# A change to a kernel

A Trainium2 kernel in raw Bass. Each change is traced through the code before it is run; then its result is given, and at the end why.

## The inputs

From the reference program:

~~~python
kernel_name = 'mk_prb_d4_jaxref_r8_2caa55'
~~~

The reference program's inputs, by name, type and shape:

~~~text
L0_attn_x: float32 [1, 2048, 128]
L0_attn_ln_g: float32 [128]
L0_attn_ln_b: float32 [128]
L0_attn_W_in: float32 [128, 512]
L0_attn_conv_w: float32 [256, 4]
L0_attn_conv_b: float32 [256]
L0_attn_W_x: float32 [256, 40]
L0_attn_W_dt: float32 [8, 256]
L0_attn_b_dt: float32 [256]
L0_attn_A_log: float32 [256, 16]
L0_attn_Dskip: float32 [256]
L0_attn_W_out: float32 [256, 128]
L0_ffn_w_gate: float32 [352, 128]
L0_ffn_w_up: float32 [352, 128]
L0_ffn_w_down: float32 [128, 352]
L1_attn_Wq: float32 [128, 128]
L1_attn_bq: float32 [128]
L1_attn_Wk: float32 [128, 128]
L1_attn_bk: float32 [128]
L1_attn_Wv: float32 [128, 128]
L1_attn_bv: float32 [128]
L1_attn_Wa: float32 [128, 1]
L1_attn_ba: float32 [1]
L1_attn_Wb: float32 [128, 1]
L1_attn_bb: float32 [1]
L1_attn_Wg: float32 [128, 128]
L1_attn_bg: float32 [128]
L1_attn_Wo: float32 [128, 128]
L1_attn_bo: float32 [128]
L1_ffn_router_w: float32 [8, 128]
L1_ffn_W1: float32 [8, 128, 512]
L1_ffn_b1: float32 [8, 512]
L1_ffn_W2: float32 [8, 512, 128]
L1_ffn_b2: float32 [8, 128]
L2_attn_Wq: float32 [128, 128]
L2_attn_bq: float32 [128]
L2_attn_Wk: float32 [128, 128]
L2_attn_bk: float32 [128]
L2_attn_Wv: float32 [128, 128]
L2_attn_bv: float32 [128]
L2_ffn_w_gate: int32 [384, 128]
L2_ffn_w_up: int32 [384, 128]
L2_ffn_w_down: int32 [128, 384]
L3_attn_Wq: float32 [128, 128]
L3_attn_bq: float32 [128]
L3_attn_Wk: float32 [128, 128]
L3_attn_bk: float32 [128]
L3_attn_Wv: float32 [128, 128]
L3_attn_bv: float32 [128]
L3_attn_Wo: float32 [128, 128]
L3_attn_bo: float32 [128]
L3_attn_m: float32 [16]
L3_ffn_w_gate: int32 [384, 128]
L3_ffn_w_up: int32 [384, 128]
L3_ffn_w_down: int32 [128, 384]
~~~

## The kernel

This version passes the check below. Parts that the changes do not touch are left out, as marked.

~~~python
import numpy as np
import concourse.bass as bass
from concourse import mybir
from contextlib import ExitStack
F32 = mybir.dt.float32
BF16 = mybir.dt.bfloat16
I32 = mybir.dt.int32
U32 = mybir.dt.uint32
ALU = mybir.AluOpType
ACT = mybir.ActivationFunctionType
AX = mybir.AxisListType
P = 128
T = 2048
TILES = T // P
BLK = 512
NBLK = T // BLK
TPB = BLK // P
LN_EPS = 1e-5
class Phase:
# ... lines 20 to 27 left out
    def sb(self, name, shape, dt=F32):
        return self.stack.enter_context(self.nc.sbuf_tensor(f"{self.name}_{name}", shape, dt))
    def sem(self, name):
        handle = self.nc.alloc_semaphore(f"{self.name}_{name}")
        Phase.semaphores.append(handle)
        return handle
# ... lines 34 to 39 left out
def blk(b):
    return bass.ts(b, BLK)
def layer_norm_phase(nc, S, name, add, out_f, pad, src=None, dst_t=None, gain=None, plus=False, arrived=None, also=None):
# ... lines 43 to 54 left out
                def _(pool):
                    also.gpsimd(pool)
                @block.sync
                def _(sp):
                    also.sync(sp)
# ... lines 60 to 123 left out
    def __init__(self, nc, S, ph, bank_turn, fetch=None):
        self.nc, self.S, self.bank_turn, self.fetch, self.add = nc, S, bank_turn, fetch, S.chained
# ... lines 126 to 200 left out
        self.nc, self.S, self.W, self.layers, self.banks = nc, S, W, layers, banks
        self.raw = ph.sb("raw", [P, len(layers), 3, HT, P], I32)
        self.wf = ph.sb("wf", [P, len(layers), 3, HT, P])
        self.loaded, self.cast, self.turned, self.copied = (ph.sem(n) for n in ("w_loaded", "w_cast", "w_turned", "w_copied"))
# ... lines 205 to 231 left out
            def _(sp):
                weights.sync(sp)
            @block.vector
            def _(dve):
                weights.vector(dve)
            @block.tensor
            def _(pe):
                weights.tensor(pe)
            @block.scalar
            def _(act):
                weights.scalar(act)
class IntFfn:
    def __init__(self, nc, S, layer, ph, banks, dst):
        self.nc, self.S, self.dst = nc, S, dst
        self.gate, self.up, self.out = banks
# ... lines 247 to 249 left out
        self.gate_done, self.up_done, self.silu_done, self.hid_done, self.down_done, self.stored = (
            ph.sem(n) for n in ("gate_done", "up_done", "silu_done", "hid_done", "down_done", "ffn_stored"))
    def tensor(self, pe, n):
# ... lines 253 to 256 left out
        self.nc.tensor.matmul(self.gate[:, :], self.wguT[:, 0, bass.ts(f, P)], x, start=True, stop=True).then_inc(self.gate_done, 1)
# ... lines 258 to 267 left out
    def scalar(self, act, n):
# ... lines 269 to 271 left out
        self.nc.scalar.activation(self.sg[n % 2][:, :], self.gate[:, :], ACT.Silu).then_inc(self.silu_done, 1)
# ... lines 273 to 279 left out
    def vector_out(self, dve, b):
        dve.wait_ge(self.down_done, b + 1)
        self.nc.vector.tensor_copy(self.dst[:, blk(b)], self.out[:, :]).then_inc(self.stored, 1)
DI, DS, DC, DR = 256, 16, 4, 8
JT = DI // P
# ... lines 285 to 290 left out
def fp4_quantize(nc, dve, src, dst, tmp, done, n0):
    amax, scale, inv, a, c = tmp
    n = n0
    def step(ins):
        nonlocal n
        n = n + 1
        ins.then_inc(done, 1)
        dve.wait_ge(done, n)
    wide = lambda s: s.unsqueeze(2).broadcast_to(list(src.shape))
    step(nc.vector.tensor_reduce(amax, src, AX.X, ALU.max, apply_absolute_value=True))
# ... lines 301 to 307 left out
    nc.vector.tensor_tensor(dst, a, wide(scale), ALU.mult).then_inc(done, 1)
    return n + 1
def fp4_scale(nc, dve, src, tmp, steps, ready, n):
    amax, scale, inv, a, c = tmp
    wide = lambda v: v.unsqueeze(2).broadcast_to(list(src.shape))
# ... lines 313 to 321 left out
def fp4_round(nc, pool, tmp, steps, ready, n):
    amax, scale, inv, a, c = tmp
    nc.gpsimd.tensor_tensor(a, a, c, ALU.add).then_inc(steps, 1)
    pool.wait_ge(steps, 2 * n + 1)
    nc.gpsimd.tensor_tensor(a, a, c, ALU.subtract).then_inc(steps, 1)
    pool.wait_ge(steps, 2 * n + 2)
    nc.gpsimd.tensor_tensor(a, a, scale.unsqueeze(2).broadcast_to(list(a.shape)), ALU.mult).then_inc(ready, 1)
def layer0_phases(nc, S, W):
    with Phase(nc, "l0") as big:
        XM = big.sb("XM", [P, DC - 1 + T])
        UC = big.sb("UC", [P, JT, T])
# ... lines 333 to 351 stand in the diff
        g_col, b_col = cols[:, 0:1], cols[:, 1:2]
        conv_b = [cols[:, 2 + j:3 + j] for j in range(JT)]
# ... lines 354 to 366 stand in the diff
                def load(dst, src):
                    sp.dma_start(dst, src).then_inc(loaded, 16)
                for i, w in enumerate(("ln_g", "ln_b")):
                    sp.dma_start(cols[:, i:i + 1], W["L0_attn_" + w].rearrange("(p a) -> p a", a=1)).then_inc(ln_loaded, 16)
                sp.wait_ge(zeroed, 2)
                for i, w in enumerate(("w_gate", "w_up")):
                    src = W["L0_ffn_" + w]
                    load(wraw[:, 3 * i * P:(3 * i + 2) * P].rearrange("p (f d) -> p f d", f=2),
                         src[0:2 * P, :].rearrange("(f p) d -> p f d", p=P))
                    load(wraw[0:FF0 - 2 * P, (3 * i + 2) * P:(3 * i + 3) * P], src[2 * P:FF0, :])
# ... lines 377 to 379 left out
                load(wx[:, :, :], W["L0_attn_W_x"].rearrange("(j p) c -> p j c", p=P))
                load(wdt[:, :], W["L0_attn_W_dt"])
                load(wout[:, :, :], W["L0_attn_W_out"].rearrange("(j p) c -> p j c", p=P))
                load(alog[:, :, :], W["L0_attn_A_log"].rearrange("(j p) s -> p j s", p=P))
                for i, w in enumerate(("conv_b", "b_dt", "Dskip")):
# ... lines 385 to 387 left out
                sp.wait_ge(ln_loaded, 32)
            @staticmethod
            def gpsimd(pool):
                nc.gpsimd.memset(wraw[96:P, 2 * P:3 * P], 0.0).then_inc(zeroed, 1)
# ... lines 392 to 408 stand in the diff
            cw_wide, expd, prepared = (ph.sem(n) for n in ("cw_wide", "expd", "prepared"))
            with ph.block() as block:
                @block.scalar
                def _(act):
                    nc.scalar.activation(alog[:, :, :], alog[:, :, :], ACT.Exp).then_inc(expd, 1)
                @block.tensor
                def _(pe):
                    for h in range(2):
                        last = nc.tensor.matmul(S.bank[h][:, :], S.ones[0:1, :], cw[0:1, h * BLK:(h + 1) * BLK],
                                                start=True, stop=True)
                    last.then_inc(cw_wide, 1)
                @block.vector
                def _(dve):
                    dve.wait_ge(cw_wide, 1)
                    for k in range(DC):
# ... lines 424 to 443 stand in the diff
            quant, turned = ph.sem("quant"), ph.sem("turned")
            nq = TPB * P // Q16
            xq = lambda b: S.TMPT[:, bass.ts(b, TPB), :].rearrange("p k (n q) -> p (k n) q", q=Q16)
            small = [[ph.sb(f"x{n}{i}", [P, nq]) for n in ("am", "sc", "in")] for i in range(2)]
# ... lines 448 to 457 stand in the diff
                        pool.wait_ge(x_scaled, b + 1)
                        fp4_round(nc, pool, tx(b), x_round, xq_ready, b)
                        if b:
                            pool.wait_ge(dt_ready, b)
                            nc.gpsimd.tensor_tensor(DTU[:, :, blk(b - 1)], DT[:, :, blk(b - 1)], UC[:, :, blk(b - 1)], ALU.mult)
                @block.tensor
                def _(pe):
                    def conv(b, j):
                        if b:
                            pe.wait_ge(uz_free, 4 * b)
                        for k in range(DC):
                            last = nc.tensor.matmul(S.bank[j][:, :], wins[:, k, j * P:(j + 1) * P],
                                                    XM[:, b * BLK + k:b * BLK + k + BLK], start=(k == 0), stop=(k == DC - 1))
                        last.then_inc(uz_done, 1)
                    for j in range(JT):
                        conv(0, j)
                    for b in range(NBLK):
                        for j in range(JT):
                            nc.tensor.matmul(S.bank[2 + j][:, :], win[:, DI + j * P:DI + (j + 1) * P],
# ... lines 477 to 502 stand in the diff
                            n = min(P, FF0 - f * P)
                            last = nc.tensor.transpose(S.bank[2 + i][:, f * P:f * P + P],
                                                       wraw[:, (3 * i + f) * P:(3 * i + f + 1) * P], S.ident[:, :])
                        last.then_inc(turned, 1)
                    for f in range(FT0):
                        n = min(P, FF0 - f * P)
                        last = nc.tensor.transpose(S.bank[4][0:n, f * P:(f + 1) * P], down[:, f * P:f * P + n], S.ident[:, :])
                    last.then_inc(turned, 1)
                @block.scalar
                def _(act):
                    def silu_u(b, j):
                        act.wait_ge(uz_done, 4 * b + j + 1)
                        nc.scalar.activation(UC[:, j, blk(b)], S.bank[j][:, :], ACT.Silu, bias=conv_b[j]).then_inc(uz_free, 1)
                    silu_u(0, 0)
                    silu_u(0, 1)
                    for b in range(NBLK):
                        for j in range(JT):
# ... lines 520 to 526 stand in the diff
                        if b:
                            act.wait_ge(dt_ready, b)
                        nc.scalar.activation(ey[:, :, :], xd[:, :, :], ACT.Exp).then_inc(ex_done, 1)
                        if b + 1 < NBLK:
                            silu_u(b + 1, 1)
                        act.wait_ge(ex_done, b + 1)
                        nc.scalar.activation(lny[:, :, :], ey[:, :, :], ACT.Ln, bias=S.one_col[:, 0:1]).then_inc(ln_done, 1)
                    for i in range(2):
                        act.wait_ge(turned, i + 1)
                        nc.scalar.activation(wgT[:, i, :], S.bank[2 + i][:, 0:FF0], ACT.Copy)
                    act.wait_ge(turned, 3)
                    nc.scalar.activation(wdT[:, 0:2, :], S.bank[4][:, 0:2 * P].rearrange("p (f d) -> p f d", f=2), ACT.Copy)
                    nc.scalar.activation(wdT[0:96, 2, :], S.bank[4][0:96, 2 * P:3 * P], ACT.Copy)
                @block.vector
                def _(dve):
                    def x_part(b):
                        if b >= 2:
                            dve.wait_ge(xq_ready, b - 1)
                        fp4_scale(nc, dve, S.XNT[:, bass.ts(b, TPB), :].rearrange("p k (n q) -> p (k n) q", q=Q16), tx(b), x_steps, x_scaled, b)
                    x_part(0)
# ... lines 547 to 565 stand in the diff
                        last.then_inc(clipped, 1)
                        if b + 1 < NBLK:
                            x_part(b + 1)
                        dve.wait_ge(ex_done, b + 1)
                        nc.vector.tensor_scalar(ser[:, :, :], ey[:, :, :], 1.0 / 3.0, -0.5, ALU.mult, ALU.add).then_inc(series, 1)
                        dve.wait_ge(series, 4 * b + 1)
                        nc.vector.tensor_tensor(ser[:, :, :], ser[:, :, :], ey[:, :, :], ALU.mult).then_inc(series, 1)
                        dve.wait_ge(series, 4 * b + 2)
                        nc.vector.scalar_tensor_tensor(ser[:, :, :], ser[:, :, :], 1.0, ey[:, :, :], ALU.add, ALU.mult).then_inc(series, 1)
                        dve.wait_ge(series, 4 * b + 3)
                        dve.wait_ge(ln_done, b + 1)
                        nc.vector.scalar_tensor_tensor(ser[:, :, :], lny[:, :, :], DT_SMALL, ser[:, :, :], ALU.add, ALU.min).then_inc(series, 1)
                        dve.wait_ge(series, 4 * b + 4)
                        for j in range(JT):
                            last = nc.vector.scalar_tensor_tensor(DT[:, j, blk(b)], S.bank[6 + j][:, :], b_dt[j], ser[:, j, :], ALU.add, ALU.max)
                        last.then_inc(dt_ready, 1)
# ... lines 582 to 711 stand in the diff
            nh = UT * FF0 // Q16
            small = [[ph.sb(f"h{n}{i}", [P, nh]) for n in ("am", "sc", "in")] for i in range(SETS)]
            wide_ = [[ph.sb(f"h{n}{i}", [P, nh, Q16]) for n in ("a", "c")] for i in range(SETS)]
            th = lambda u: [v[:, :] for v in small[u % SETS]] + [v[:, :, :] for v in wide_[u % SETS]]
            xqT = DT[:, 0, :]
# ... lines 717 to 719 left out
            (x_turned, xqT_ready, gu_done, silu_done, hid_done, h_steps, h_scaled, h_round, hq_ready, h_turned, hqT_ready, out_done,
             out_ready) = (
                ph.sem(n) for n in ("x_turned", "xqT_ready", "gu_done", "silu_done", "hid_done", "h_steps", "h_scaled", "h_round", "hq_ready",
                                    "h_turned", "hqT_ready", "out_done", "out_ready"))
            BG, BT, BX, BO = S.bank[0:4], S.bank[4:6], S.bank[6], S.bank[7]
            unit = lambda u: slice(u * UW, (u + 1) * UW)
            bt = lambda f: BT[f // 2][:, (f % 2) * UW:(f % 2 + 1) * UW]
            with ph.block() as block:
# ... lines 728 to 746 left out
                def _(pool):
                    for u in range(NU):
                        pool.wait_ge(h_scaled, u + 1)
                        fp4_round(nc, pool, th(u), h_round, hq_ready, u)
                @block.tensor
                def _(pe):
# ... lines 753 to 767 left out
                    def turn(u):
# ... lines 769 to 797 left out
                def _(act):
                    def silus(u):
                        b = u * UT // TPB
                        if u * UT % TPB == 0:
                            act.wait_ge(x_turned, b + 1)
                            nc.scalar.activation(xqT[:, blk(b)], BX[:, :], ACT.Copy).then_inc(xqT_ready, 1)
# ... lines 804 to 832 left out
CAP = -(-T * 5 // (NE * 4))
NORM_EPS = 1e-12
SLOTS = (NE - 1) * CAP
# ... lines 836 to 838 left out
def layer1_phases(nc, S, W):
    with Phase(nc, "l1") as big:
# ... lines 841 to 843 left out
        row = lambda w: w.rearrange("(a p) -> a p", a=1)
        with Phase(nc, "l1at") as att:
# ... lines 846 to 850 left out
            with Phase(nc, "l1p") as ph:
# ... lines 852 to 858 left out
                    ph.sem(n) for n in ("loaded", "zeroed", "rw_turned", "w_ready", "wide", "bwide_ready", "kv_done", "biased",
                                        "qg_done", "qg_ready"))
                LOADS = 13
                class Meanwhile:
# ... lines 863 to 878 left out
                    def gpsimd(pool):
# ... lines 880 to 883 left out
                        nc.gpsimd.affine_select(out=upto[:, :], in_=upto[:, :], compare_op=ALU.is_ge, fill=0.0, base=0,
                                                pattern=[[1, P]], channel_multiplier=-1).then_inc(made, 1)
# ... lines 886 to 888 left out
                        for l in range(LEVELS):
# ... lines 890 to 893 left out
                            for base, cm, st in ((0, 1, -2 * s), (s - 1, -1, 2 * s)):
                                n += 1
                                pool.wait_ge(made, n)
                                nc.gpsimd.affine_select(out=both, in_=both, compare_op=ALU.is_ge, fill=0.0, base=base,
                                                        pattern=[[st, P // (2 * s)], [0, 2 * s]], channel_multiplier=cm).then_inc(made, 1)
# ... lines 899 to 919 left out
                    def _(act):
                        for n in range(2 * NBLK):
                            i, b = divmod(n, NBLK)
                            act.wait_ge(qg_done, n + 1)
                            nc.scalar.activation((QT, GT)[i][:, blk(b)], S.bank[n % 2][:, :], (ACT.Identity, ACT.Sigmoid)[i],
                                                 bias=bqg[:, i:i + 1]).then_inc(qg_ready, 1)
                    @block.vector
                    def _(dve):
                        dve.wait_ge(rw_turned, 1)
                        nc.vector.tensor_copy(wt[:, KVC - NE:KVC], S.bank[7][:, 0:NE]).then_inc(w_ready, 1)
                        dve.wait_ge(wide, 1)
                        nc.vector.tensor_copy(bwide[:, :], S.bank[6][:, 0:KVC]).then_inc(bwide_ready, 1)
                        dve.wait_ge(bwide_ready, 1)
                        for t in range(CH):
                            dve.wait_ge(kv_done, t + 1)
                            nc.vector.tensor_tensor(KVA[:, t, :], S.bank[2 + t % 4][:, 0:KVC], bwide[:, :], ALU.add).then_inc(biased, 1)
# ... lines 936 to 957 left out
                    def _(sp):
                        ffn_weights.sync(sp)
                    @block.gpsimd
                    def _(pool):
                        for t in range(CH):
                            nc.gpsimd.indirect_dma_start(out=E.gx, out_offset=bass.IndirectOffsetOnAxis(ap=E.slot[:, t:t + 1], axis=0),
                                                         in_=S.XNT[:, t, :], in_offset=None).then_inc(E.scattered, 16)
# ... lines 965 to 1223 left out
                    ph.sem(n) for n in ("loaded", "zeroed", "u_done", "ut_done", "u_ready", "ut_ready", "s_done", "st_new", "ss_new", "p_done",
                                        "p_ready", "o_done", "og_ready", "y_done"))
                with ph.block() as block:
                    @block.sync
                    def _(sp):
                        sp.dma_start(wo[:, :], W["L1_attn_Wo"]).then_inc(loaded, 16)
                        sp.dma_start(bo[:, :], col(W["L1_attn_bo"])).then_inc(loaded, 16)
                        fetch_rows(sp, S, E)
                    @block.gpsimd
                    def _(pool):
                        nc.gpsimd.memset(ST[0][:, :], 0.0)
                        nc.gpsimd.memset(SS[0][:, :], 0.0).then_inc(zeroed, 1)
                        add_expert_zero(nc, pool, S, E)
# ... lines 1237 to 1323 left out
def fetch_rows(sp, S, E):
    full, rest = divmod(SLOTS, P)
# ... lines 1326 to 1336 left out
class ExpertZero:
    def __init__(self, nc, S, E, ph, first, count, banks):
        self.nc, self.S, self.E, self.first, self.count = nc, S, E, first, count
        self.up_bank, self.out_bank = banks[0:2], banks[2:4]
        self.hid = [ph.sb(f"hid{i}", [P, FE, BLK]) for i in range(2)]
        self.h_done, self.h_ready, self.y_done, self.y_ready = (ph.sem(n) for n in ("h_done", "h_ready", "y_done", "y_ready"))
    def tensor_up(self, pe, j):
        b, f = divmod(j, FE)
        at = self.S.XPAD + (self.first + b) * BLK
# ... lines 1346 to 1365 left out
def route_phase(nc, S, W, KVA, E):
        with Phase(nc, "l1r") as ph:
# ... lines 1368 to 1376 left out
            before = ph.sb("before", [P, P])
# ... lines 1378 to 1397 left out
            with ph.block() as block:
# ... lines 1399 to 1417 left out
                def _(pool):
# ... lines 1419 to 1427 left out
                    nc.gpsimd.affine_select(out=before[:, :], in_=before[:, :], compare_op=ALU.is_gt, fill=0.0, base=0,
                                            pattern=[[1, P]], channel_multiplier=-1).then_inc(made, 1)
# ... lines 1430 to 1468 left out
                def _(dve):
                    n = 0
                    def step(ins):
                        nonlocal n
                        n += 1
                        ins.then_inc(steps, 1)
                        dve.wait_ge(steps, n)
# ... lines 1476 to 1502 left out
                    for j in range(CH):
                        if j >= 2:
                            dve.wait_ge(ranked, j - 1)
                        a, lo, hi, p = ahead[j % 2], j * P, (j + 1) * P, prob[:, j:j + 1]
# ... lines 1507 to 1527 left out
def experts_phase(nc, S, W, E):
        with Phase(nc, "l1x") as ph:
# ... lines 1530 to 1535 left out
            wide = lambda q: min(BLK, SLOTS - q * BLK)
            tiles = [(k * P, min(P, CAP - k * P)) for k in range(CT)]
            with ph.block() as block:
                @block.sync
                def _(sp):
                    for e in range(1, NE):
                        sp.wait_ge(ys_ready, 2 * e)
                        at = (e - 1) * CAP
                        sp.dma_start(E.gy[at:at + (CT - 1) * P, :].rearrange("(n p) d -> p n d", p=P), ys[:, e - 1, 0:CT - 1, :]).then_inc(E.stored, 16)
                        sp.dma_start(E.gy[at + (CT - 1) * P:at + CAP, :], ys[0:tiles[-1][1], e - 1, CT - 1, :]).then_inc(E.stored, 16)
                @block.gpsimd
                def _(pool):
                    pool.wait_ge(E.stored, E.stores)
# ... lines 1549 to 1582 left out
                def _(act):
                    for q in range(0, GROUPS, 2):
                        act.wait_ge(x_turned, q + 1)
                        nc.scalar.activation(XG[:, q * BLK:q * BLK + wide(q)], S.bank[q][:, 0:wide(q)], ACT.Copy).then_inc(xg_act, 1)
                    for e in range(1, NE):
                        if e >= 3:
                            act.wait_ge(y_done, e - 2)
                        for f in (0, 2):
                            act.wait_ge(h_done, (e - 1) * FE + f + 1)
                            nc.scalar.activation(hid[e % 2][:, f, :], S.bank[f][:, 0:CAP], ACT.Relu, bias=E.b1[:, e * FE + f:e * FE + f + 1]).then_inc(h_act, 1)
# ... lines 1593 to 1617 left out
def layer2_phases(nc, S, W):
    if not S.chained:
        int_ffn_weights(nc, S, W, 2)
    with Phase(nc, "l2a") as ph:
# ... lines 1622 to 1636 left out
            ph.sem(n) for n in ("loaded", "mask_made", "qkv_done", "qkv_ready", "scored", "masked", "mx_ready", "shifted",
                                "ex_ready", "tot_ready", "rtot_ready", "pr_ready", "pr_turned", "pT_ready", "o_done", "o_ready"))
# ... lines 1639 to 1646 left out
        with ph.block() as block:
            @block.sync
            def _(sp):
                for i, n in enumerate("qkv"):
                    sp.dma_start(wqkv[:, i, :], W["L2_attn_W" + n]).then_inc(loaded, 16)
                    sp.dma_start(bias[:, i:i + 1], col(W["L2_attn_b" + n])).then_inc(loaded, 16)
            @block.gpsimd
            def _(pool):
# ... lines 1655 to 1657 left out
                for n, (m, base, cm, st) in enumerate(steps):
                    pool.wait_ge(mask_made, n + 1)
                    nc.gpsimd.affine_select(out=mask[:, m, :], in_=mask[:, m, :], compare_op=ALU.is_ge, fill=NEG, base=base,
                                            pattern=[[0, 3], [st, P]], channel_multiplier=cm).then_inc(mask_made, 1)
                for n, (m, base, st) in enumerate(((0, -REACH, 1), (2, P - 1 - REACH, -1))):
                    pool.wait_ge(mask_made, n + 3)
                    nc.gpsimd.affine_select(out=mask[:, m, :], in_=mask[:, m, :], compare_op=ALU.is_ge, fill=NEG, base=base,
                                            pattern=[[st, P]], channel_multiplier=0).then_inc(mask_made, 1)
# ... lines 1666 to 1813 left out
HEADS, HD = 16, 8
L2_EPS = 1e-12
def layer3_phases(nc, S, W):
    if not S.chained:
        int_ffn_weights(nc, S, W, 3)
    with Phase(nc, "l3a") as ph:
# ... lines 1820 to 1840 left out
            ph.sem(n) for n in ("loaded", "mrep_done", "wide", "small", "heads_made", "bwide_done", "qkv_done", "biased", "squared", "summed", "rooted",
                                "clipped", "rn_ready", "normed", "q_turned", "qhT_ready", "kv_done", "kvT_ready", "m2_done", "m2_ready", "o_done"))
        row = lambda w: w.rearrange("(a p) -> a p", a=1)
# ... lines 1844 to 1848 left out
        with ph.block() as block:
            @block.sync
            def _(sp):
                for i, n in enumerate("qkv"):
                    sp.dma_start(wqkv[:, i, :], W["L3_attn_W" + n]).then_inc(loaded, 16)
                    sp.dma_start(brow[0:1, bass.ts(i, P)], row(W["L3_attn_b" + n])).then_inc(loaded, 16)
                sp.dma_start(wo[:, :], W["L3_attn_Wo"]).then_inc(loaded, 16)
                sp.dma_start(bo[:, :], W["L3_attn_bo"].rearrange("(p a) -> p a", a=1)).then_inc(loaded, 16)
                sp.dma_start(mrow[0:1, :], row(W["L3_attn_m"])).then_inc(loaded, 16)
            @block.gpsimd
            def _(pool):
                nc.gpsimd.memset(heads[:, :, :], 1.0).then_inc(heads_made, 1)
                for n, (base, cm, st) in enumerate(((0, 1, -HD), (HD - 1, -1, HD))):
                    pool.wait_ge(heads_made, n + 1)
                    nc.gpsimd.affine_select(out=heads[:, :, :], in_=heads[:, :, :], compare_op=ALU.is_ge, fill=0.0, base=base,
                                            pattern=[[st, HEADS], [0, HD]], channel_multiplier=cm).then_inc(heads_made, 1)
# ... lines 1865 to 2006 left out
    S = Shared()
    Phase.semaphores = []
    with Phase(nc, "all") as ph:
        S.bank = [ph.stack.enter_context(nc.psum_tensor(f"bank{i}", [P, 512], F32)) for i in range(8)]
        S.XPAD = 2
        S.chained = CHAINED
        S.X = ph.sb("X", [P, TILES, P])
        S.XNT = ph.sb("XNT", [P, TILES, P])
        S.TMPT = ph.sb("TMPT", [P, TILES, P])
        S.XF = ph.sb("XF", [P, T + 2 * S.XPAD])
        S.OUTF = ph.sb("OUTF", [P, T])
        S.ident = ph.sb("ident", [P, P])
        S.ones = ph.sb("ones", [P, P])
        S.eps = ph.sb("eps", [P, 1])
        S.one_col = S.ones
        S.ffn = {layer: (ph.sb(f"wguT{layer}", [P, 2, HID]), ph.sb(f"wdT{layer}", [P, HT, P])) for layer in FFN_LAYERS}
        S.slot = ph.sb("slot", [P, TILES], U32)
        S.gy = nc.dram_tensor("gy", (SLOTS + T, P), F32, kind="Internal").ap()
        S.x_loaded = [ph.sem(f"x_loaded{b}") for b in range(NBLK)]
# ... lines 2026 to 2028 left out
            def _(sp):
                for b in range(NBLK):
                    sp.dma_start(S.X[:, bass.ts(b, TPB), :], W["L0_attn_x"].rearrange("a (n p) d -> p (a n) d", p=P)[:, bass.ts(b, TPB), :]).then_inc(S.x_loaded[b], 16)
                if not CHAINED:
                    for b in range(NBLK):
                        sp.wait_ge(S.x_loaded[b], 16)
            @block.gpsimd
            def _(pool):
                nc.gpsimd.memset(S.ident[:, :], 0.0).then_inc(const, 1)
                nc.gpsimd.memset(S.ones[:, :], 1.0)
                nc.gpsimd.memset(S.eps[:, :], LN_EPS)
                nc.gpsimd.memset(S.XF[:, 0:S.XPAD], 0.0)
                nc.gpsimd.memset(S.XF[:, S.XPAD + T:], 0.0)
                pool.wait_ge(const, 1)
                nc.gpsimd.affine_select(out=S.ident[:, :], in_=S.ident[:, :], compare_op=ALU.not_equal, fill=1.0,
                                        base=0, pattern=[[-1, P]], channel_multiplier=1).then_inc(const, 1)
# ... lines 2045 to 2051 left out
            def _(pe):
                for b in range(NBLK):
                    for k in range(TPB):
                        last = nc.tensor.transpose(S.bank[b][:, bass.ts(k, P)], S.OUTF[:, bass.ts(b * TPB + k, P)], S.ident[:, :])
                    last.then_inc(turned, 1)
            @block.vector
            def _(dve):
                for b in range(NBLK):
                    dve.wait_ge(turned, b + 1)
                    nc.vector.tensor_tensor(S.X[:, bass.ts(b, TPB), :], S.X[:, bass.ts(b, TPB), :],
                                            S.bank[b][:, :].rearrange("p (k d) -> p k d", k=TPB), ALU.add).then_inc(summed, 1)
            @block.sync
            def _(sp):
                tokens = out.rearrange("a (n p) d -> p (a n) d", p=P)
                for b in range(NBLK):
                    sp.wait_ge(summed, b + 1)
                    sp.dma_start(tokens[:, bass.ts(b, TPB), :], S.X[:, bass.ts(b, TPB), :]).then_inc(stored, 16)
                sp.wait_ge(stored, 16 * NBLK)
def kernel(**inputs):
# ... lines 2071 to 2074 left out
    for name, value in inputs.items():
        a = np.ascontiguousarray(value)
        arrays[f"in_{name}"] = a
        W[name] = nc.dram_tensor(f"in_{name}", a.shape, mybir.dt.from_np(a.dtype), kind="ExternalInput").ap()
# ... lines 2079 to 2082 left out
~~~

## The check

Each version is built for the chip and then run in the instruction-level simulator with its race detector on. The run must end, and the outputs must be finite and agree with the reference within bounds. A version can fail by a data race, a semaphore race, a deadlock, NaN or inf, wrong values, a read of memory that it has not written, or a refusal by the build. The simulator fills memory that was never written with NaN and refuses most reads of bytes that still belong to an earlier tile. The race detector takes semaphore waits and drains, with what follows from them, as order. Queue order serves between TensorE's matmuls and transposes, except in the row-tile case below; on another engine it does not order a compute instruction's write after an earlier compute instruction's read, whatever the distance. It also counts as data races, when nothing orders them, two engines on one PSUM bank and 32-partition quadrant, reads included; two matmuls from different row tiles of one tiling mode into one bank and quadrant; and two Pool instructions in which different Q7 cores both read or both write the same 16 partitions, the cores being counted from each operand's start partition. A wait on an engine's compute instruction covers its earlier compute instructions. Most reads of SBUF or PSUM bytes last written under another tensor's name are refused, padding included.

## Change 1, to the kernel above

~~~diff
--- before.py
+++ after.py
@@ -333,19 +333,17 @@
         ZS = big.sb("ZS", [P, JT, T])
         DT = big.sb("DT", [P, JT, T])
         DTU = big.sb("DTU", [P, JT, T])
-        BC3 = big.sb("BC3", [96, T], BF16)
+        DBC = big.sb("DBC", [DR + 2 * DS, T])
         win = big.sb("win", [P, 2 * DI])
         wins = big.sb("wins", [P, DC, DI])
         cw = big.sb("cw", [1, DI * DC])
         wx = big.sb("wx", [P, JT, DR + 2 * DS])
-        wx3 = big.sb("wx3", [P, JT, 96])
         wdt = big.sb("wdt", [DR, DI])
         wout = big.sb("wout", [P, JT, P])
         cols = big.sb("cols", [P, 2 + 3 * JT])
         alog = big.sb("alog", [P, JT, DS])
         negA = big.sb("negA", [P, JT, DS])
         diagD = big.sb("diagD", [P, JT, P])
-        sel = big.sb("sel", [96, 2 * DS, P], BF16)
         wraw = big.sb("wraw", [P, 9 * P])
         wgT = big.sb("wgT", [P, 2, FF0])
         wdT = big.sb("wdT", [P, FT0, P])
@@ -354,13 +352,10 @@
         b_dt = [cols[:, 4 + j:5 + j] for j in range(JT)]
         dskip = [cols[:, 6 + j:7 + j] for j in range(JT)]
         down = wraw[:, 6 * P:6 * P + FF0]
-        loaded, zeroed, sel_made = (big.sem(n) for n in ("loaded", "zeroed", "sel_made"))
+        c_rows = nc.dram_tensor("c_rows", (DS, T), F32, kind="Internal").ap()
+        loaded, zeroed = (big.sem(n) for n in ("loaded", "zeroed"))
         ln_loaded = big.sem("ln_loaded")
         LOADS = 17
-        def select(pool, q):
-            pool.wait_ge(sel_made, q + 1)
-            nc.gpsimd.affine_select(out=sel[:, :, :], in_=sel[:, :, :], compare_op=ALU.not_equal, fill=1.0, base=-32 * q,
-                                    pattern=[[-1, 2 * DS], [0, P]], channel_multiplier=1).then_inc(sel_made, 1)
         class Meanwhile:
             @staticmethod
             def sync(sp):
@@ -392,17 +387,13 @@
                 nc.gpsimd.memset(wraw[96:P, 5 * P:6 * P], 0.0).then_inc(zeroed, 1)
                 pool.wait_ge(zeroed, 2)
                 nc.gpsimd.memset(XM[:, 0:DC - 1], 0.0).then_inc(zeroed, 1)
-                nc.gpsimd.memset(wx3[:, :, :], 0.0).then_inc(zeroed, 1)
-                nc.gpsimd.memset(sel[:, :, :], 0.0).then_inc(sel_made, 1)
-                select(pool, 0)
-                select(pool, 1)
         class Selectors:
             @staticmethod
             def sync(sp):
                 sp.wait_ge(loaded, 16 * LOADS)
             @staticmethod
             def gpsimd(pool):
-                select(pool, 2)
+                pass
         layer_norm_phase(nc, S, "l0n1", None, None, 0, plus=True, arrived=S.x_loaded, also=Meanwhile)
         layer_norm_phase(nc, S, "l0n2", None, XM, DC - 1, src=S.XNT, dst_t=S.TMPT, gain=(g_col, b_col), also=Selectors)
         with Phase(nc, "l0w") as ph:
@@ -424,20 +415,16 @@
                         for h in range(2):
                             wide = S.bank[h][:, :].rearrange("p (d k) -> p d k", k=DC)[:, :, k]
                             nc.vector.tensor_tensor(wins[:, k, h * P:(h + 1) * P], win[:, h * P:(h + 1) * P], wide, ALU.mult)
-                    for r in range(3):
-                        nc.vector.tensor_copy(wx3[:, :, 32 * r:32 * r + 2 * DS], wx[:, :, DR:DR + 2 * DS])
                     for j in range(JT):
                         nc.vector.tensor_scalar(diagD[:, j, :], S.ident[:, :], dskip[j], None, ALU.mult)
                     dve.wait_ge(expd, 1)
                     nc.vector.tensor_scalar(negA[:, :, :], alog[:, :, :], -1.0, None, ALU.mult).then_inc(prepared, 1)
                     dve.wait_ge(prepared, 1)
         with Phase(nc, "l0p") as ph:
-            dtr = ph.sb("dtr", [DR, T])
             xd = ph.sb("xd", [P, JT, BLK])
             ey = ph.sb("ey", [P, JT, BLK])
             lny = ph.sb("lny", [P, JT, BLK])
             ser = ph.sb("ser", [P, JT, BLK])
-            rest = ph.sb("rest", [96, BLK])
             nw = (6 * P + FF0) // Q16
             tmp = [ph.sb(n, [P, nw])[:, :] for n in ("amax", "scale", "inv")] + \
                   [ph.sb(n, [P, nw, Q16])[:, :, :] for n in ("a", "c")]
@@ -448,10 +435,16 @@
             xc = [ph.sb(f"xc{i}", [P, nq, Q16]) for i in range(2)]
             tx = lambda b: [v[:, :] for v in small[b % 2]] + [xq(b), xc[b % 2][:, :, :]]
             x_steps, x_scaled, x_round, xq_ready = (ph.sem(n) for n in ("x_steps", "x_scaled", "x_round", "xq_ready"))
-            uz_done, uz_free, dbc_done, dtr_done, split, dt_done, clipped, ex_done, ln_done, series, dt_ready = (
-                ph.sem(n) for n in ("uz_done", "uz_free", "dbc_done", "dtr_done", "split", "dt_done", "clipped",
+            uz_done, uz_free, dbc_done, dbc_ready, c_stored, dt_done, clipped, ex_done, ln_done, series, dt_ready = (
+                ph.sem(n) for n in ("uz_done", "uz_free", "dbc_done", "dbc_ready", "c_stored", "dt_done", "clipped",
                                     "ex_done", "ln_done", "series", "dt_ready"))
             with ph.block() as block:
+                @block.sync
+                def _(sp):
+                    for b in range(NBLK):
+                        sp.wait_ge(dbc_ready, b + 1)
+                        sp.dma_start(c_rows[:, blk(b)], DBC[DR + DS:DR + 2 * DS, blk(b)]).then_inc(c_stored, 16)
+                    sp.wait_ge(c_stored, 16 * NBLK)
                 @block.gpsimd
                 def _(pool):
                     for b in range(NBLK):
@@ -477,26 +470,23 @@
                                              XM[:, DC - 1 + b * BLK:DC - 1 + (b + 1) * BLK],
                                              start=True, stop=True).then_inc(uz_done, 1)
                         pe.wait_ge(uz_free, 4 * b + 2)
-                        if b:
-                            pe.wait_ge(split, 5 * b)
-                            pe.wait_ge(dtr_done, b)
+                        if b >= 2:
+                            pe.wait_ge(dbc_ready, b - 1)
                         for j in range(JT):
-                            nc.tensor.matmul(S.bank[4][0:DR, :], wx[:, j, 0:DR], UC[:, j, blk(b)], start=(j == 0), stop=(j == JT - 1))
-                        for j in range(JT):
-                            last = nc.tensor.matmul(S.bank[5][0:96, :], wx3[:, j, :], UC[:, j, blk(b)], start=(j == 0), stop=(j == JT - 1))
+                            last = nc.tensor.matmul(S.bank[4 + b % 2][0:DR + 2 * DS, :], wx[:, j, :], UC[:, j, blk(b)], start=(j == 0), stop=(j == JT - 1))
                         last.then_inc(dbc_done, 1)
                         if b + 1 < NBLK:
                             conv(b + 1, 0)
-                        pe.wait_ge(dtr_done, b + 1)
+                        pe.wait_ge(dbc_ready, b + 1)
                         if b:
                             pe.wait_ge(dt_ready, b)
                         for j in range(JT):
-                            last = nc.tensor.matmul(S.bank[6 + j][:, :], wdt[:, j * P:(j + 1) * P], dtr[:, blk(b)], start=True, stop=True)
+                            last = nc.tensor.matmul(S.bank[6 + j][:, :], wdt[:, j * P:(j + 1) * P], DBC[0:DR, blk(b)], start=True, stop=True)
                         last.then_inc(dt_done, 1)
                         if b + 1 < NBLK:
                             conv(b + 1, 1)
                     pe.wait_ge(uz_free, 4 * NBLK)
-                    pe.wait_ge(dtr_done, NBLK)
+                    pe.wait_ge(dbc_ready, NBLK)
                     pe.wait_ge(quant, 9)
                     for i in range(2):
                         for f in range(FT0):
@@ -520,7 +510,7 @@
                             act.wait_ge(uz_done, 4 * b + 3 + j)
                             nc.scalar.activation(ZS[:, j, blk(b)], S.bank[2 + j][:, :], ACT.Silu).then_inc(uz_free, 1)
                         act.wait_ge(dbc_done, b + 1)
-                        nc.scalar.activation(dtr[:, blk(b)], S.bank[4][0:DR, :], ACT.Copy).then_inc(dtr_done, 1)
+                        nc.scalar.activation(DBC[:, blk(b)], S.bank[4 + b % 2][0:DR + 2 * DS, :], ACT.Copy).then_inc(dbc_ready, 1)
                         if b + 1 < NBLK:
                             silu_u(b + 1, 0)
                         act.wait_ge(clipped, b + 1)
@@ -547,19 +537,6 @@
                     w3 = wraw[:, 0:6 * P + FF0].rearrange("p (n q) -> p n q", q=Q16)
                     fp4_quantize(nc, dve, w3, w3, tmp, quant, 0)
                     for b in range(NBLK):
-                        dve.wait_ge(dbc_done, b + 1)
-                        n = 5 * b
-                        nc.vector.tensor_copy(BC3[:, blk(b)], S.bank[5][0:96, :]).then_inc(split, 1)
-                        for i, lo in enumerate((32, 64)):
-                            dve.wait_ge(split, n + 1 + 2 * i)
-                            for q in range(lo, 96, 32):
-                                src = S.bank[5][q:q + 32, :] if i == 0 else rest[q:q + 32, :]
-                                last = nc.vector.tensor_tensor(rest[q:q + 32, :], src, BC3[q:q + 32, blk(b)], ALU.subtract)
-                            last.then_inc(split, 1)
-                            dve.wait_ge(split, n + 2 + 2 * i)
-                            for q in range(lo, 96, 32):
-                                last = nc.vector.tensor_copy(BC3[q:q + 32, blk(b)], rest[q:q + 32, :])
-                            last.then_inc(split, 1)
                         dve.wait_ge(dt_done, b + 1)
                         for j in range(JT):
                             last = nc.vector.tensor_scalar(xd[:, j, :], S.bank[6 + j][:, :], b_dt[j], 20.0, ALU.add, ALU.min)
@@ -582,130 +559,116 @@
                     dve.wait_ge(dt_ready, NBLK)
                     nc.vector.tensor_tensor(DTU[:, :, blk(NBLK - 1)], DT[:, :, blk(NBLK - 1)], UC[:, :, blk(NBLK - 1)], ALU.mult)
         with Phase(nc, "l0s") as ph:
-            bu = [ph.sb(f"bu{i}", [P, JT, BLK]) for i in range(2)]
-            decay = [ph.sb(f"decay{i}", [P, JT, BLK]) for i in range(2)]
-            h = [ph.sb(f"h{i}", [P, JT, BLK]) for i in range(2)]
-            cs = [ph.sb(f"cs{i}", [P, BLK]) for i in range(4)]
-            hc = [ph.sb(f"hc{i}", [P, JT, BLK]) for i in range(2)]
-            hlast = ph.sb("hlast", [P, JT, DS])
-            bank_b, bank_c, bank_y = S.bank[0:2], S.bank[2:4], S.bank[4:6]
-            b_wide, c_wide, bu_ready, c_ready, decay_ready, h_ready, hc_ready, y_added, saved, gated = (
-                ph.sem(n) for n in ("b_wide", "c_wide", "bu_ready", "c_ready", "decay_ready", "h_ready", "hc_ready",
-                                    "y_added", "saved", "gated"))
-            H0 = 2 * JT
-            HC0 = 4
-            QUAD = 4
-            LAST = NBLK * DS - 1
-            wide = lambda c: c.unsqueeze(1).broadcast_to([P, JT, BLK])
+            HB = T // 2
+            STEPS = 2 * DS
+            RING, CRING = 3, 4
+            h = [ph.sb(f"h{i}", [P, JT, HB]) for i in range(RING)]
+            decay = [ph.sb(f"decay{i}", [P, JT, HB]) for i in range(2)]
+            hc = [ph.sb("hc0", [P, JT, HB])[:, :, :], XM[:, 0:T].rearrange("p (j t) -> p j t", j=JT)]
+            carry = ph.sb("carry", [P, JT, DS])
+            cs = [S.OUTF[:, 0:HB], S.OUTF[:, HB:T], S.XF[:, S.XPAD:S.XPAD + HB], S.XF[:, S.XPAD + HB:S.XPAD + T]]
+            bank_y = lambda j, i: S.bank[4 + 2 * j + i]
+            b_wide, bu_ready, decay_ready, h_ready, carried, hc_ready, y_added, gated = (
+                ph.sem(n) for n in ("b_wide", "bu_ready", "decay_ready", "h_ready", "carried", "hc_ready", "y_added", "gated"))
+            c_loaded = [ph.sem(f"c_loaded{i}") for i in range(CRING)]
+            half = lambda k: slice(k // DS * HB, (k // DS + 1) * HB)
             with ph.block() as block:
+                @block.sync
+                def _(sp):
+                    for k in range(STEPS):
+                        if k >= CRING:
+                            sp.wait_ge(hc_ready, k - CRING + 1)
+                        sp.dma_start(cs[k % CRING], c_rows[k % DS:k % DS + 1, half(k)].broadcast_to([P, HB])).then_inc(c_loaded[k % CRING], 16)
                 @block.tensor
                 def _(pe):
-                    def add_y(n, e, stop):
-                        pe.wait_ge(hc_ready, n + 1 + HC0)
+                    def spread(k):
+                        row = S.ident[0:DR + 2 * DS, DR + k % DS:DR + k % DS + 1].broadcast_to([DR + 2 * DS, P])
+                        if k >= 2:
+                            pe.wait_ge(bu_ready, k - 1)
+                        for i in range(2):
+                            at = k // DS * HB + i * BLK
+                            last = nc.tensor.matmul(S.bank[2 * (k % 2) + i][:, :], row, DBC[:, at:at + BLK], start=True, stop=True)
+                        last.then_inc(b_wide, 1)
+                    spread(0)
+                    spread(1)
+                    for k in range(STEPS):
+                        if k + 2 < STEPS:
+                            spread(k + 2)
+                        if k % DS == 0:
+                            if k:
+                                pe.wait_ge(gated, k // DS)
+                            for j in range(JT):
+                                for i in range(2):
+                                    at = k // DS * HB + i * BLK
+                                    nc.tensor.matmul(bank_y(j, i)[:, :], diagD[:, j, :], UC[:, j, at:at + BLK], start=True, stop=False)
+                        pe.wait_ge(hc_ready, k + 1)
                         for j in range(JT):
-                            last = nc.tensor.matmul(bank_y[j][:, :], S.ident[:, :], hc[e][:, j, :], start=False, stop=stop)
+                            for i in range(2):
+                                last = nc.tensor.matmul(bank_y(j, i)[:, :], S.ident[:, :], hc[k % 2][:, j, i * BLK:(i + 1) * BLK],
+                                                        start=False, stop=(k % DS == DS - 1))
                         last.then_inc(y_added, 1)
-                    def spread(s, b, e):
-                        nc.tensor.matmul(bank_b[e][:, :], sel[:, s, :], BC3[:, blk(b)], start=True, stop=True).then_inc(b_wide, 1)
-                        nc.tensor.matmul(bank_c[e][:, :], sel[:, s + DS, :], BC3[:, blk(b)], start=True, stop=True).then_inc(c_wide, 1)
-                    def step(n, b, e, add, after, stop=False):
-                        if after:
-                            if not isinstance(n, int) or n:
-                                pe.wait_ge(bu_ready, n)
-                                pe.wait_ge(c_ready, n)
-                            spread(*after, 1 - e)
-                        if add:
-                            add_y(n - 2, e, stop)
-                    spread(0, 0, 0)
-                    for b in range(NBLK):
-                        for e in range(2):
-                            step(b * DS + e, b, e, b > 0, (e + 1, b), stop=(e == 1))
-                        if b:
-                            pe.wait_ge(gated, b)
-                        for j in range(JT):
-                            nc.tensor.matmul(bank_y[j][:, :], diagD[:, j, :], UC[:, j, blk(b)], start=True, stop=False)
-                        with pe.Fori(1, DS // 2 - 1) as half:
-                            for e in range(2):
-                                step(half * 2 + (b * DS + e), b, e, True, (half * 2 + (e + 1), b))
-                        step(b * DS + DS - 2, b, 0, True, (DS - 1, b))
-                        step(b * DS + DS - 1, b, 1, True, (0, b + 1) if b + 1 < NBLK else None)
-                    for e in range(2):
-                        add_y(LAST - 1 + e, e, e == 1)
                 @block.scalar
                 def _(act):
-                    def step(n, s, b, q):
-                        e = q % 2
+                    def forget(k, j):
+                        if k >= 2:
+                            act.wait_ge(h_ready, JT * (k - 2) + j + 1)
+                        nc.scalar.activation(decay[k % 2][:, j, :], DT[:, j, half(k)], ACT.Exp,
+                                             scale=negA[:, j, k % DS:k % DS + 1]).then_inc(decay_ready, 1)
+                    for k in range(2):
                         for j in range(JT):
-                            act.wait_ge(h_ready, n * JT + (j + 1))
-                            nc.scalar.activation(decay[e][:, j, :], DT[:, j, blk(b)], ACT.Exp,
-                                                 scale=negA[:, j, bass.ds(s, 1)]).then_inc(decay_ready, 1)
-                        act.wait_ge(c_wide, n + 1)
-                        act.wait_ge(hc_ready, n + 1)
-                        nc.scalar.activation(cs[q][:, :], bank_c[e][:, :], ACT.Copy).then_inc(c_ready, 1)
-                    for b in range(NBLK):
-                        with act.Fori(0, DS // QUAD) as turn:
-                            for q in range(QUAD):
-                                step(turn * QUAD + (b * DS + q), turn * QUAD + q, b, q)
+                            forget(k, j)
+                    for k in range(STEPS):
+                        for j in range(JT):
+                            if k + 2 < STEPS:
+                                forget(k + 2, j)
+                        if k < DS:
+                            act.wait_ge(h_ready, JT * (k + 1))
+                            nc.scalar.activation(carry[:, :, k:k + 1], h[k % RING][:, :, HB - 1:HB], ACT.Copy).then_inc(carried, 1)
                 @block.gpsimd
                 def _(pool):
-                    def step(n, q):
-                        e = q % 2
-                        pool.wait_ge(c_ready, n + 1)
-                        pool.wait_ge(h_ready, n * JT + (JT + H0))
-                        if not isinstance(n, int) or n >= 2:
-                            pool.wait_ge(y_added, n - 1)
-                        nc.gpsimd.tensor_tensor(hc[e][:, :, :], h[e][:, :, :], wide(cs[q][:, :]), ALU.mult).then_inc(hc_ready, 1)
-                    nc.gpsimd.memset(hc[0][:, 0, 0:1], 0.0).then_inc(hc_ready, HC0)
-                    for b in range(NBLK):
-                        if b == 0:
-                            for q in range(QUAD):
-                                step(q, q)
-                        with pool.Fori(1 if b == 0 else 0, DS // QUAD) as turn:
-                            for q in range(QUAD):
-                                step(turn * QUAD + (b * DS + q), q)
+                    for k in range(STEPS):
+                        pool.wait_ge(c_loaded[k % CRING], 16 * (k // CRING + 1))
+                        pool.wait_ge(h_ready, JT * (k + 1))
+                        if k >= 2:
+                            pool.wait_ge(y_added, k - 1)
+                        nc.gpsimd.tensor_tensor(hc[k % 2][:, :, :], h[k % RING][:, :, :], cs[k % CRING].unsqueeze(1).broadcast_to([P, JT, HB]),
+                                                ALU.mult).then_inc(hc_ready, 1)
                 @block.vector
                 def _(dve):
-                    nc.vector.memset(hlast[:, :, :], 0.0).then_inc(h_ready, H0)
-                    def input_of(n, b, e):
-                        dve.wait_ge(b_wide, n + 1)
-                        if not isinstance(n, int) or n >= 2:
-                            dve.wait_ge(h_ready, n * JT + (H0 - JT))
-                        nc.vector.tensor_tensor(bu[e][:, :, :], DTU[:, :, blk(b)], wide(bank_b[e][:, :]), ALU.mult).then_inc(bu_ready, 1)
-                    def scan(n, s, b, e, j):
-                        dve.wait_ge(decay_ready, n * JT + (j + 1))
-                        nc.vector.tensor_tensor_scan(h[e][:, j, :], decay[e][:, j, :], bu[e][:, j, :],
-                                                     hlast[:, j, bass.ds(s, 1)], ALU.mult, ALU.add).then_inc(h_ready, 1)
-                    def step(n, s, b, e, before, after):
-                        dve.wait_ge(bu_ready, n + 1)
-                        dve.wait_ge(hc_ready, n + (HC0 - 1))
-                        if not isinstance(n, int) or n >= 2:
-                            dve.wait_ge(saved, n - 1)
-                        scan(n, s, b, e, 0)
-                        if after is not None:
-                            input_of(n + 1, after, 1 - e)
-                        if before is not None:
-                            if after is None:
-                                dve.wait_ge(h_ready, n * JT + H0)
-                            nc.vector.tensor_scalar(hlast[:, :, bass.ds(before, 1)], h[1 - e][:, :, BLK - 1:BLK], 1.0, None, ALU.mult).then_inc(saved, 1)
-                        scan(n, s, b, e, 1)
-                    def gate(b):
-                        dve.wait_ge(y_added, (b + 1) * DS)
+                    def input_of(k):
+                        dve.wait_ge(b_wide, k + 1)
+                        if k >= RING:
+                            dve.wait_ge(hc_ready, k - RING + 1)
+                            dve.wait_ge(carried, min(k - RING + 1, DS))
+                        for i in range(2):
+                            at = k // DS * HB + i * BLK
+                            last = nc.vector.tensor_tensor(h[k % RING][:, :, bass.ts(i, BLK)], DTU[:, :, at:at + BLK],
+                                                           S.bank[2 * (k % 2) + i][:, :].unsqueeze(1).broadcast_to([P, JT, BLK]), ALU.mult)
+                        last.then_inc(bu_ready, 1)
+                    def scan(k, j):
+                        dve.wait_ge(bu_ready, k + 1)
+                        dve.wait_ge(decay_ready, JT * k + j + 1)
+                        if k >= DS:
+                            dve.wait_ge(carried, k - DS + 1)
+                        before = carry[:, j, k % DS:k % DS + 1] if k >= DS else 0.0
+                        nc.vector.tensor_tensor_scan(h[k % RING][:, j, :], decay[k % 2][:, j, :], h[k % RING][:, j, :],
+                                                     before, ALU.mult, ALU.add).then_inc(h_ready, 1)
+                    def gate(n):
+                        dve.wait_ge(y_added, (n + 1) * DS)
                         for j in range(JT):
-                            last = nc.vector.tensor_tensor(ZS[:, j, blk(b)], bank_y[j][:, :], ZS[:, j, blk(b)], ALU.mult)
+                            for i in range(2):
+                                at = n * HB + i * BLK
+                                last = nc.vector.tensor_tensor(ZS[:, j, at:at + BLK], bank_y(j, i)[:, :], ZS[:, j, at:at + BLK], ALU.mult)
                         last.then_inc(gated, 1)
-                    dve.wait_ge(h_ready, H0)
-                    input_of(0, 0, 0)
-                    for b in range(NBLK):
-                        step(b * DS, 0, b, 0, DS - 1 if b else None, b)
-                        step(b * DS + 1, 1, b, 1, 0, b)
-                        if b:
-                            gate(b - 1)
-                        with dve.Fori(1, DS // 2 - 1) as half:
-                            for e in range(2):
-                                step(half * 2 + (b * DS + e), half * 2 + e, b, e, half * 2 + (e - 1), b)
-                        step(b * DS + DS - 2, DS - 2, b, 0, DS - 3, b)
-                        step(b * DS + DS - 1, DS - 1, b, 1, DS - 2, b + 1 if b + 1 < NBLK else None)
-                    gate(NBLK - 1)
+                    input_of(0)
+                    for k in range(STEPS):
+                        scan(k, 0)
+                        if k + 1 < STEPS:
+                            input_of(k + 1)
+                        scan(k, 1)
+                        if k == DS + 1:
+                            gate(0)
+                    gate(1)
         with Phase(nc, "l0f") as ph:
             UT = 2
             NU, UW, SETS = TILES // UT, UT * P, 3
~~~

### Trace

**1. Hunks in order.**
- Big buffers: BC3, wx3 and sel go. DBC [40, T] F32 arrives.
- Semaphore sel_made and `select` go. DRAM c_rows [16, 2048] arrives.
- Meanwhile loses two memsets and two selects. `Selectors.gpsimd` becomes `pass`.
- l0w loses the wx3 copies.
- l0p loses dtr and rest. Semaphores dtr_done and split become dbc_ready and c_stored. An SP body stores the C rows.
- PE in l0p: one 40-column projection into bank 4 + b%2. dt reads `DBC[0:DR]`.
- Scalar copies 40 rows. Vector loses the split.
- l0s is rewritten: 32 steps over halves of 1024, h ring of 3, decay and hc rings of 2, cs ring of 4 in OUTF and XF, hc[1] in XM, banks 0-3 for B and 4-7 for y, and new semaphores including `c_loaded[4]`.

**2. Removed setup.** Does any wait need the fourth zeroed increment or sel_made? The printed waits are `sp.wait_ge(zeroed, 2)` and `pool.wait_ge(zeroed, 2)`, and the two wraw memsets meet them. The loads are untouched, so LOADS = 17 stands. l0w still ends by waiting on prepared. Lines 377-379 and 385-387 are left out.

**3. l0p, banks 4 and 5.** For b=0 the projection goes to bank 4, b=1 to bank 5, and b=2 returns to bank 4 after `pe.wait_ge(dbc_ready, 1)`, which is Scalar's copy of b=0. For b=3 the wait is 2. The final `down` transposes into bank 4 come after dbc_ready 4. Output is partitions 0:40, and Scalar reads 0:40 from partition 0, so the operands are legal. UC of block b is covered by uz_free 4b+2.

**4. l0p, dt and the removed vector waits.** PE waits dbc_ready b+1 before it reads `DBC[0:DR, blk(b)]`. Banks 6 and 7 are rewritten only after dt_ready b. Vector lost its dbc_done wait; does something rest on it? The xd write waits dt_done b+1. Scalar's read of the old xd finished before ex_done b, which Vector waited on in the previous trip. ser is rewritten after dt_done b+1, which PE gave after dt_ready b, so the old readers are done. The last DTU product reads UC of block 3; dt_done 4 leads back through PE to uz_free 14. No hole opens.

**5. l0p progress.** Scalar does the z silus (uz_free 4b+4), then waits dbc_done b+1, which PE increments before conv(b+1, 0). PE then waits dbc_ready b+1, given before Scalar waits for clipped. There is no cycle.

**6. C through DRAM.** SP stores DBC rows 24:40 after dbc_ready b+1, and at the end waits c_stored 64, the full count of four DMAs. The Trainium skill's DMA page says that only the full increment means the data has landed; 64 is reached only when all have. The loads come in the next phase's block on the same SP. wx columns are 8 dt, 16 B, 16 C, so row 24 is C of state 0, matching the old `DR + 2 * DS` slice.

**7. c_loaded.** Can two DMAs in flight share one semaphore? Load 4 into slot 0 waits hc_ready 1. Pool step 0 had itself waited c_loaded[0] at 16, so one DMA is in flight per semaphore. Load 31 waits hc_ready 28, which is step 27 on slot 3. Thresholds for slot 0 are 16, 32, …, 128 at k=28. Both the reuse and the count hold.

**8. B rows.** The stationary operand is ident column 8 + s over 40 partitions, repeated with step 0: [40, 128]. The moving operand is DBC [40, 512]. The product gives row 8+s, state s of B, on 128 partitions. All of DBC is written and finite, so zero weights bring no NaN. spread(2) into banks 0 and 1 waits bu_ready 1, the product of step 0. spread(31) waits 30. Each matmul fills one bank of 512 fp32.

**9. h ring.** input_of(3) writes h[0] again. Its readers are Pool step 0 (hc_ready 1), Scalar's carry copy (carried 1), and scan(0), which precedes Pool's product. input_of(18) waits hc_ready 16 and carried 16. input_of(31) waits hc_ready 29 and carried 16; steps ≥ 16 have no carry copy. scan(k, j) waits bu_ready k+1, and that increment sits on the second product, covering the first. The scan writes over its own second input at the same indices, one element after the other; that pattern has no shifted overlap.

**10. decay and carry.** decay_ready order is (0,0), (0,1), (1,0), (1,1), (2,0), …, so `JT * k + j + 1` names forget(k, j). forget(2, 0) waits h_ready 1 and forget(31, 1) waits 60, each the matching scan two steps earlier. Is the carry right across halves? scan(16) reads column 0 after carried 1, and scan(31) column 15 after carried 16. The first half starts from 0.0.

**11. Turn of the halves, a possible deadlock.** PE at k=16 issues spread(18) (bu_ready 17, given in Vector's trip 15), then waits gated 1. Vector must finish trip 17 first. scan(16) and scan(17) need decays released by scans 14 and 15. input_of(18) needs b_wide 19, already issued, and hc_ready 16, for which Pool step 15 needs y_added 14. scan(17, 1) follows, then gate(0) waits y_added 16, which PE gave at k=15. Pool step 18 needs y_added 17 and only blocks later work. The cycle does not close.

**12. hc and y.** Pool step k waits y_added k-1 before it overwrites hc[k%2]. PE waits hc_ready k+1. Each y bank opens with its own start=True matmul over the whole bank, so no other group clears its bits. The gates wait 16 and 32, and PE rewrites banks 4-7 only after gated 1. Pool has only SBUF operands, and Vector has one PSUM input.

**13. Borrowed memory.** XM was last read by the l0p convolutions, and Pool writes all of 0:2048 of it before PE reads hc[1]. The cs slices in XF are 2:1026 and 1026:2050, so both pads survive. Each slice is written by its DMA under that name. Whether an l0f line left out reads old XM, XF or OUTF is not visible; the printed layer 0 norms write no XF or OUTF.

**14. Space.** Per partition: Shared is about 51.3 KB with HT = 3 (assumed). Big is XM and four [JT, T] 73,740, DBC 8,192, the rest about 22,880, total 104,812. l0s is 24,576 + 16,384 + 8,192 + 128 = 49,280. The sum is near 205,400 against about 212,800 usable, so it fits with about 7 KB left. Semaphores grow by one net.

**15. Weighing.** Nothing traced leads to a failure. The riskiest new access is the in-place h ring of three with readers on Pool and Scalar, closed by `dve.wait_ge(hc_ready, k - RING + 1)` and the carried wait beside it. What remains open is the step-0 stationary operand, the space sum and the unseen lines. The forecast is a pass.

Verdict before the run: it passes the check (chance of passing: 82 in 100).

### Result

The version passed the check. It also gave the right result on a Trainium2 chip.

## Why change 1 passed

A near version deadlocked:

~~~text
DeadlockException: Deadlock detected!
simulate(): machine quiescent with 52 timeline(s) still parked — deadlock:
  core 0 I-1158: parked on SemWait { wait: SyncWait { sync_type: semaphore, id: 150, ant_name: Some("l0s_h_ready"), wait_mode: sem_ge_imm, wait_value: Some(36), wait_reg: None }, receive_overhead_ns: 8 }
  core 0 I-1277: parked on SemWait { wait: SyncWait { sync_type: semaphore, id: 150, ant_name: Some("l0s_h_ready"), wait_mode: sem_ge_imm, wait_value: Some(36), wait_reg: None }, receive_overhead_ns: 8 }
[cut]
~~~

From that version to this one:

~~~diff
--- before.py
+++ after.py
@@ -593,4 +593,6 @@
                     spread(1)
                     for k in range(STEPS):
+                        if k + 2 < STEPS:
+                            spread(k + 2)
                         if k % DS == 0:
                             if k:
@@ -600,6 +602,4 @@
                                     at = k // DS * HB + i * BLK
                                     nc.tensor.matmul(bank_y(j, i)[:, :], diagD[:, j, :], UC[:, j, at:at + BLK], start=True, stop=False)
-                        if k + 2 < STEPS:
-                            spread(k + 2)
                         pe.wait_ge(hc_ready, k + 1)
                         for j in range(JT):
~~~

The schedule is tightest at k = 16, where PE runs `pe.wait_ge(gated, k // DS)`. `gate(0)` runs only after `scan(17, 1)`. In Vector's order `input_of(18)` comes before that scan and waits b_wide 19, which `spread(18)` gives. In this version `spread(k + 2)` stands above the gated wait. Its own wait, bu_ready 17, is met by `input_of(16)` in Vector's trip 15, so spread(18) is issued and Vector reaches the gate.

The near version has `spread(k + 2)` below the gated wait. PE then waits for gated 1 before spread(18), while Vector waits for b_wide 19 before the gate. Vector has finished `scan(17, 0)`, so h_ready stands at 35. The two printed instructions are parked on h_ready 36. Two waits in the code have that value: Pool's `JT * (k + 1)` at k = 17, and Scalar's `JT * (k - 2) + j + 1` for forget(19, 1). The printed instructions are likely these two. They are victims; the waits of PE and Vector that form the cycle are in the cut part.

The rule comes from the code: each engine issues its own waits in program order, so a producer must stand before any wait that depends on its consumer.

The trace in hindsight. The forecast was right. Step 11 decided it: it walked the turn of the halves, placed spread(18) before the gated wait, and found b_wide 19 "already issued" when `input_of(18)` needs it. That is the point where the near version stops. One detail is false: step 13 says that the convolutions in l0p read XM last, but PE issues the z projections of the last block, which read `XM[:, DC - 1 + b * BLK:DC - 1 + (b + 1) * BLK]`, after the last `conv`. They too are in l0p, so the conclusion of the step stands. Step 15 calls the h ring the riskiest access; the near run shows that the order in step 11 was also one move away from failing. Step 13 left open readers of old XM, XF or OUTF in unprinted lines, and step 14 assumed HT = 3. The passing result shows that no such reader did harm, that the buffers fit, whatever HT is, and that the stationary operand repeated with step 0 is accepted in this build; the correct chip result agrees.

To carry over. When a loop prefetches work for a later step and also waits for a gate on another engine, check at the boundary trip that the prefetch is issued above the gate wait if the other engine consumes it before it opens the gate.
